# A change to a kernel

A Trainium2 kernel in raw Bass. Each change is traced through the code before it is run; then its result is given, and at the end why.

## The inputs

From the reference program:

~~~python
kernel_name = 'mk_adj_preln_d2_adj_r2_819f32'
~~~

The reference program's inputs, by name, type and shape:

~~~text
x: float32 [3327, 256]
adj: float32 [3327, 3327]
L0_gnn_W1: float32 [256, 64]
L0_gnn_W2: float32 [64, 64]
L0_gnn_W3: float32 [256, 64]
L0_gnn_U1: float32 [2, 256, 256]
L0_gnn_U2: float32 [2, 256, 256]
L0_gnn_U3: float32 [2, 256, 256]
L0_gnn_gamma: float32 [256]
L0_gnn_beta: float32 [256]
L1_gnn_weight: float32 [256, 256]
L1_gnn_bias: float32 [256]
L1_gnn_node_w: float32 [256, 1]
L1_gnn_edge_w: float32 [256, 256]
~~~

## The kernel

This version passes the check below. Parts that the changes do not touch are left out, as marked.

~~~python
from contextlib import ExitStack
import numpy as np
import concourse.bass as bass
from concourse import mybir
ALU = mybir.AluOpType
ACT = mybir.ActivationFunctionType
F32 = mybir.dt.float32
F16 = mybir.dt.float16
BF16 = mybir.dt.bfloat16
AX = mybir.AxisListType
P = 128
N = 3327
NT = -(-N // P)
NPAD = NT * P
D = 256
DA = 64
KC = D // P
HALF = NT // 2
CH = 512
NCH = -(-N // CH)
NPAIR = NT // 2
GRP = 4
# ... lines 23 to 34 stand in the diff
    def start(self, base):
        self.base, self.n = base, 0
    def link(self, ins):
        self.n += 1
        ins.then_inc(self.sem, 1)
        self.eng.wait_ge(self.sem, self.base + self.n)
def chunk_width(c):
    return min(CH, N - c * CH)
def group_blocks(q):
    return range(GRP * q, min(GRP * q + GRP, NT))
def program(nc, x, adjT, adjR, W1T, W2, W3, U1, U2, U3, gamma, beta, weight, bias, node_w, edge_w, ident_in, out):
    with ExitStack() as ctx:
        def scratch(name, shape):
            return nc.dram_tensor(name, shape, F32, kind="Internal").ap()
        h_d = scratch("h_d", (NT, P, D))
        sx_d = [scratch(f"sx{s}_d", (NT, P, D * (s + 1))) for s in range(2)]
        xa_d = [scratch(f"xa{s}_d", (NT, P, D)) for s in range(2)]
# ... lines 52 to 65 stand in the diff
        csum = sb("csum", [P, NT], F32)
        def spread(stat):
            return stat.unsqueeze(2).to_broadcast([P, NT, D])
        def normalize(own, act_in, act_out, v, sq, mean, var, root, inv, tmp):
            own.link(nc.vector.tensor_reduce(mean[:], v[:], AX.X, ALU.add))
            own.link(nc.vector.tensor_scalar(mean[:], mean[:], 1.0 / D, None, ALU.mult))
            nc.vector.tensor_tensor(v[:], v[:], spread(mean[:]), ALU.subtract).then_inc(act_in, 1)
            own.eng.wait_ge(act_in, 1)
            own.eng.wait_ge(act_out, 1)
# ... lines 75 to 89 left out
        with ExitStack() as l0:
            sb0 = sb_in(l0)
            qs = sb0("qs", [P, NPAD], F16)
            kh2 = sb0("kh2", [P, NPAD], F16)
            kl2 = sb0("kl2", [P, NPAD], F16)
            wq2 = sb0("wq2", [P, KC, P], F32)
# ... lines 96 to 116 stand in the diff
            hth = sb1("hth", [P, KC, NPAD], F16)
            htl = sb1("htl", [P, KC, NPAD], F16)
            sup = sb1("sup", [P, NT, 2 * D], F16)
            natt = sb1("natt", [P, NT], F32)
            phase_mid(nc, sem, psum, sb_in, locals())
# ... lines 122 to 133 stand in the diff
        w2 = sb("w2", [DA, DA], F32)
        sq = sb("sq", [P, NT, D], F32)
        mean, var, root, inv, tmp = (sb(n, [P, NT], F32) for n in ("mean0", "var0", "root0", "inv0", "tmp0"))
        loaded, consts, own_dve = sem("h_loaded"), sem("h_consts"), sem("h_own_dve")
        var_ready, root_ready = sem("h_var_ready"), sem("h_root_ready")
        h_ready, h_stored = sem("h_ready"), sem("h_stored")
        w12_done, w12_ready = sem("h_w12_done"), sem("h_w12_ready")
        xt_done, xt_ready = sem("h_xt_done"), sem("h_xt_ready")
        qk_done, q_high, k_high, qk_taken = sem("h_qk_done"), sem("h_q_high"), sem("h_k_high"), sem("h_qk_taken")
        block = c.enter_context(nc.Block())
        @block.sync
        def _(sp):
            sp.dma_start(xs[:], x).then_inc(loaded, 16)
            sp.dma_start(ident[:], ident_in).then_inc(loaded, 16)
# ... lines 148 to 150 left out
                sp.dma_start(wk2[:, :, half * DA:(half + 1) * DA],
                             W3.rearrange("(c p) n -> p c n", p=P)).then_inc(loaded, 16)
# ... lines 153 to 184 stand in the diff
                    dve.wait_ge(q_high, t + 1)
                    own.link(nc.vector.tensor_tensor(qs[DA:P, cols], psum[3][DA:P, 0:P], q16[DA:P, 0, :], ALU.subtract))
                    nc.vector.tensor_copy(qs[0:DA, cols], q16[0:DA, 0, :]).then_inc(qk_taken, 1)
        @block.scalar
        def _(act):
            act.wait_ge(w12_done, 1)
            for half in range(2):
                nc.scalar.activation(wq2[:, :, half * DA:(half + 1) * DA],
                                     psum[0][:, 0:KC * DA].rearrange("p (c n) -> p c n", c=KC), ACT.Copy).then_inc(w12_ready, 1)
            env["square_and_root"](act, var_ready, root_ready, xs, sq, var, root)
            act.sem_inc(qk_taken, 1)
# ... lines 196 to 202 stand in the diff
                    act.wait_ge(qk_taken, 1 + t)
                    nc.scalar.activation(q16[:, 0, :], psum[3][:, 0:P], ACT.Copy).then_inc(q_high, 1)
        @block.tensor
        def _(pe):
            pe.wait_ge(loaded, 96)
            for k in range(KC):
                last = nc.tensor.matmul(psum[0][:, k * DA:(k + 1) * DA], w1t[:, k * P:(k + 1) * P], w2[:], start=True, stop=True)
# ... lines 210 to 222 stand in the diff
                    for w, bank in ((wk2, 2), (wq2, 3)):
# ... lines 224 to 456 stand in the diff
        sb = sb_in(c)
# ... lines 458 to 464 stand in the diff
        loaded, own_dve, own_sp = sem("b_loaded"), sem("b_own_dve"), sem("b_scales")
        t_in = [sem("b_tin0"), sem("b_tin1")]
        xt_done, xt_ready = sem("b_xt_done"), sem("b_xt_ready")
        qk_done, q_high, k_high, uz_done, z_ready, z_stored = (sem("b_" + n) for n in (
# ... lines 469 to 471 left out
        def _(sp):
# ... lines 473 to 475 left out
            with sp.Fori(0, NPAIR) as m:
                for u in range(2):
                    t = 2 * m + u
                    sp.wait_ge(z_ready, 1 + 2 * m)
                    for n, dram in enumerate((sx_d[0], xa_d[0], h_d)):
                        sp.dma_start(tin[:, u, n, :], dram[bass.ds(t, 1)].rearrange("a p d -> p (a d)")).then_inc(t_in[u], 16)
        @block.vector
        def _(dve):
            own = Own(dve, own_dve)
            own.link(nc.vector.tensor_scalar(csum[:], csum[:], 1.0, None, ALU.add))
            own.link(nc.vector.tensor_scalar(csum[:], csum[:], 1e-12, None, ALU.max))
# ... lines 487 to 493 stand in the diff
                    own.start(5 + PER * t)
# ... lines 495 to 507 stand in the diff
                    nc.vector.tensor_tensor(qs[DA:P, cols], psum[3][DA:P, 0:P], q16[DA:P, :], ALU.subtract)
                    nc.vector.tensor_copy(qs[0:DA, cols], q16[0:DA, :])
# ... lines 510 to 514 left out
                    nc.vector.scalar_tensor_tensor(out=z[:, u], in0=psum[4][:, D:2 * D], scalar=cinv[:, t1], in1=z[:, u],
                                                   op0=ALU.mult, op1=ALU.add).then_inc(z_ready, 1)
# ... lines 517 to 532 left out
        def _(pe):
# ... lines 534 to 537 left out
            with pe.Fori(0, NPAIR) as m:
                for u in range(2):
# ... lines 540 to 542 left out
                    for n in range(2):
                        for k in range(KC):
                            b = n * KC + k
                            last = nc.tensor.transpose(psum[1][:, b * P:(b + 1) * P], tin[:, u, n, k * P:(k + 1) * P], ident[:])
# ... lines 547 to 549 left out
                    for w, bank in ((wk2, 2), (wq2, 3)):
                        for k in range(KC):
                            last = nc.tensor.matmul(psum[bank][:, 0:P], w[:, k, :], xT[:, u, KC + k, :], start=(k == 0), stop=(k == KC - 1))
# ... lines 553 to 555 left out
                    for k in range(KC):
                        last = nc.tensor.matmul(psum[5][:, 0:D], xT[:, u, KC + k, :], u3[:, k, :], start=(k == 0), stop=(k == KC - 1))
                    last.then_inc(uz_done, 1)
def flat(ap):
    return ap.rearrange("p a d -> p (a d)")
def phase_mid(nc, sem, psum, sb_in, env):
    U1, U2, U3 = env["U1"], env["U2"], env["U3"]
    ident, z_d, x1_d = env["ident"], env["z_d"], env["x1_d"]
    sx_d, xa_d, rinv, cinv = (env[n] for n in ("sx_d", "xa_d", "rinv", "cinv"))
    hth, htl, sup, natt = (env[n] for n in ("hth", "htl", "sup", "natt"))
    with ExitStack() as c:
        sb = sb_in(c)
# ... lines 568 to 577 left out
        tin = sb("m_tin", [P, 2, 4, D], F32)
# ... lines 579 to 584 left out
        loaded, own_dve = sem("m_loaded"), sem("m_own_dve")
        t_in = [sem("m_tin0"), sem("m_tin1")]
        xt_done, xt_ready, uz_done, y_ready = (sem("m_" + n) for n in ("xt_done", "xt_ready", "uz_done", "y_ready"))
# ... lines 588 to 731 left out
    ident, adjR, x1_d, out = env["ident"], env["adjR"], env["x1_d"], env["out"]
    hth, htl, sup, natt = (env[n] for n in ("hth", "htl", "sup", "natt"))
    psL, psT, psA = psum[0:2], psum[2:4], psum[4:6]
    with ExitStack() as c:
        sb = sb_in(c)
# ... lines 737 to 740 left out
        wh = sb("e_wh", [P, 2, CH], F16)
        wl = sb("e_wl", [P, 2, CH], F16)
        xr = sb("e_xr", [P, 2, D], F32)
        bias = sb("e_bias", [P, D], F32)
        o = sb("e_out", [P, 2, D], F32)
        mx = sb("e_mx", [P, 2, NCH], F32)
        nb, den, fac = (sb("e_" + n, [P, 2], F32) for n in ("nb", "den", "fac"))
        S = {n: sem("e_" + n) for n in (
            "bias_in", "adj_in0", "adj_in1", "xr_in0", "xr_in1", "lg_done", "lg_free", "nb_ready", "exp_done", "w_ready",
            "tr_done", "hi_done", "lo_done", "ax_done", "out_ready", "out_stored0", "out_stored1", "own_dve", "zero", "pen_ready")}
# ... lines 751 to 789 left out
                    nc.gpsimd.tensor_tensor(em[:, u], em[:, u], adj[:, u], ALU.mult).then_inc(S["w_ready"], 1)
        @block.scalar
        def _(act):
            def exps(t, par):
                act.wait_ge(S["nb_ready"], t + 1)
                act.wait_ge(S["out_ready"], t + 1)
                nc.scalar.activation(em[:, par, 0:N], em[:, par, 0:N], ACT.Exp, bias=nb[:, par:par + 1],
                                     accum_out=den[:, par:par + 1]).then_inc(S["exp_done"], 1)
            def body(t, m, par, last):
                if not last:
                    exps(t + 1, 1 - par)
                for q in range(NGRP):
                    g = NGRP * t + q
                    b = (NGRP * par + q) % 2
                    w = P * len(group_blocks(q))
                    act.wait_ge(S["tr_done"], g + 1)
                    act.wait_ge(S["ax_done"], g + 1)
                    nc.scalar.activation(wh[:, b, 0:w], psT[b][:, 0:w], ACT.Copy).then_inc(S["hi_done"], 1)
# ... lines 808 to 820 left out
            def take(t, par):
                for ch in range(NCH):
                    b = (NCH * par + ch) % 2
                    w = chunk_width(ch)
                    dve.wait_ge(S["lg_done"], NCH * t + ch + 1)
                    nc.vector.tensor_scalar(em[:, par, ch * CH:ch * CH + w], psL[b][:, 0:w], 1.0, None, ALU.mult, ALU.max,
                                            accum_out=mx[:, par, ch:ch + 1]).then_inc(S["lg_free"], 1)
                dve.wait_ge(S["lg_free"], 2 + NCH * (t + 1))
                nc.vector.tensor_reduce(nb[:, par:par + 1], mx[:, par], AX.X, ALU.max, negate=True).then_inc(S["nb_ready"], 1)
            def body(t, m, par, last):
                own.start(1 + PER * t)
                if not last:
                    take(t + 1, 1 - par)
                for q in range(NGRP):
                    b = (NGRP * par + q) % 2
                    w = P * len(group_blocks(q))
                    dve.wait_ge(S["hi_done"], NGRP * t + q + 1)
                    nc.vector.tensor_tensor(wl[:, b, 0:w], psT[b][:, 0:w], wh[:, b, 0:w], ALU.subtract).then_inc(S["lo_done"], 1)
                if not isinstance(t, int):
                    penalty(t + 2, par, m + 1)
                own.link(nc.vector.reciprocal(fac[:, par:par + 1], den[:, par:par + 1]))
                own.link(nc.vector.tensor_tensor(fac[:, par:par + 1], fac[:, par:par + 1], natt[:, bass.ds(t, 1)], ALU.mult))
                dve.wait_ge(S[f"xr_in{par}"], 16 * m + 16)
                own.link(nc.vector.tensor_tensor(xr[:, par], xr[:, par], bias[:], ALU.add))
                dve.wait_ge(S[f"out_stored{par}"], 16 + 16 * m)
                dve.wait_ge(S["ax_done"], 2 + NGRP * (t + 1))
                nc.vector.scalar_tensor_tensor(out=o[:, par], in0=psA[par][:, 0:D], scalar=fac[:, par:par + 1], in1=xr[:, par],
                                               op0=ALU.mult, op1=ALU.add).then_inc(S["out_ready"], 1)
# ... lines 849 to 932 left out
~~~

## The check

Each version is built for the chip and then run in the instruction-level simulator with its race detector on. The run must end, and the outputs must be finite and agree with the reference within bounds. A version can fail by a data race, a semaphore race, a deadlock, NaN or inf, wrong values, a read of memory that it has not written, or a refusal by the build. The simulator fills memory that was never written with NaN and refuses most reads of bytes that still belong to an earlier tile. The race detector takes semaphore waits and drains, with what follows from them, as order. Queue order serves between TensorE's matmuls and transposes, except in the row-tile case below; on another engine it does not order a compute instruction's write after an earlier compute instruction's read, whatever the distance. It also counts as data races, when nothing orders them, two engines on one PSUM bank and 32-partition quadrant, reads included; two matmuls from different row tiles of one tiling mode into one bank and quadrant; and two Pool instructions in which different Q7 cores both read or both write the same 16 partitions, the cores being counted from each operand's start partition. A wait on an engine's compute instruction covers its earlier compute instructions. Most reads of SBUF or PSUM bytes last written under another tensor's name are refused, padding included.

## Change 1, to the kernel above

~~~diff
--- before.py
+++ after.py
@@ -23,12 +23,15 @@
 NGRP = -(-NT // GRP)
 EPS = 1e-5
 P_NUC = 0.9
-LN_PSCALE = 10 * float(np.log(2.0))
 NEG_BIG = -9000000000000000.0
 BISECT = 19
 LOG_STEP = 8.0
 LEAST = 0.9 * (1 - P_NUC) / N
-HROW = 2 * D + 2
+HROW = D + 1
+TRIPLES = -(-NT // 3)
+BEATS = 2 * BISECT + 2
+PIECES = (0, 7, 14, 20, 26)
+NPIECE = len(PIECES) - 1
 class Own:
     def __init__(self, eng, sem):
         self.eng, self.sem, self.base, self.n = eng, sem, 0, 0
@@ -52,14 +55,12 @@
         z_d = scratch("z_d", (NT, P, D))
         x1_d = scratch("x1_d", (P, NT, D))
         psum = [ctx.enter_context(nc.psum_tensor(f"bank{b}", [P, CH], F32)) for b in range(8)]
-        psL, psT, psA, psS = psum[0:2], psum[2:4], psum[4:6], psum[6:8]
         def sb_in(stack):
             return lambda name, shape, dt: stack.enter_context(nc.sbuf_tensor(name, shape, dt))
         def sem(name):
             return ctx.enter_context(nc.semaphore(name))
         sb = sb_in(ctx)
         ident = sb("ident", [P, P], F32)
-        identh = sb("identh", [P, P], F16)
         rinv = sb("rinv", [P, NT], F32)
         cinv = sb("cinv", [P, NT], F32)
         rsum = sb("rsum", [P, NT], F32)
@@ -96,21 +97,16 @@
             wk2 = sb0("wk2", [P, KC, P], F32)
             with ExitStack() as s0:
                 sbs = sb_in(s0)
-                hb = sbs("hb", [P, NT, HROW], F16)
+                hb = sbs("hb", [P, NT, HROW], F32)
                 phase_h(nc, sem, psum, sb_in, locals())
-                layer_step(nc, sem, psL, psT, psA, psS, sb_in, 0, qs, kh2, kl2, adjT, identh, ident,
-                           lambda j: hb[:, j, 0:D], lambda j: hb[:, j, D + 2:HROW],
-                           lambda j: hb[:, j, 0:D + 1], lambda j: hb[:, j, D + 2:HROW],
+                layer_step(nc, sem, psum, sb_in, 0, qs, kh2, kl2, adjT, ident, hb, hb,
                            sx_d[0], xa_d[0], rsum, csum)
             with ExitStack() as s1:
                 sbs = sb_in(s1)
-                x2h = sbs("x2h", [P, NT, 2 * D], F16)
-                x2l = sbs("x2l", [P, NT, 2 * D], F16)
-                xab = sbs("xab", [P, NT, 2 * D], F16)
+                x2 = sbs("x2", [P, NT, 2 * D], F32)
+                xab = sbs("xab", [P, NT, D], F32)
                 phase_between(nc, sem, psum, sb_in, locals())
-                layer_step(nc, sem, psL, psT, psA, psS, sb_in, 1, qs, kh2, kl2, adjT, identh, ident,
-                           lambda j: xab[:, j, 0:D], lambda j: xab[:, j, D:2 * D],
-                           lambda j: x2h[:, j, :], lambda j: x2l[:, j, :],
+                layer_step(nc, sem, psum, sb_in, 1, qs, kh2, kl2, adjT, ident, x2, xab,
                            sx_d[1], xa_d[1], rsum, csum)
         with ExitStack() as l1:
             sb1 = sb_in(l1)
@@ -122,12 +118,11 @@
             phase_edges(nc, sem, psum, sb_in, locals())
 def phase_h(nc, sem, psum, sb_in, env):
     x, W1T, W2, W3, ident_in = env["x"], env["W1T"], env["W2"], env["W3"], env["ident_in"]
-    ident, identh, hb, h_d = env["ident"], env["identh"], env["hb"], env["h_d"]
+    ident, hb, h_d = env["ident"], env["hb"], env["h_d"]
     qs, kh2, kl2, wq2, wk2 = (env[n] for n in ("qs", "kh2", "kl2", "wq2", "wk2"))
     with ExitStack() as c:
         sb = sb_in(c)
         xs = sb("xs", [P, NT, D], F32)
-        hrow = sb("hrow", [P, 2, D], F32)
         xT = sb("xT", [P, 2, KC, P], F32)
         q16 = sb("q16", [P, 2, P], F16)
         w1t = sb("w1t", [DA, D], F32)
@@ -153,32 +148,22 @@
             with sp.Fori(0, NPAIR) as m:
                 for u in range(2):
                     sp.wait_ge(h_ready, 2 * m + u + 1)
-                    sp.dma_start(h_d[bass.ds(2 * m + u, 1)].rearrange("a p d -> p (a d)"), hrow[:, u, :]).then_inc(h_stored, 16)
-            sp.wait_ge(h_stored, 16 + 16 * NT)
+                    sp.dma_start(h_d[bass.ds(2 * m + u, 1)].rearrange("a p d -> p (a d)"), flat(hb[:, bass.ds(2 * m + u, 1), 0:D])).then_inc(h_stored, 16)
+            sp.wait_ge(h_stored, 16 * NT)
         @block.vector
         def _(dve):
             own = Own(dve, own_dve)
             dve.wait_ge(loaded, 96)
-            nc.vector.tensor_copy(identh[:], ident[:]).then_inc(consts, 1)
-            nc.vector.memset(hb[:, :, D:D + 2], 1.0).then_inc(consts, 1)
+            nc.vector.memset(hb[:, :, D:HROW], 1.0).then_inc(consts, 1)
             env["normalize"](own, var_ready, root_ready, xs, sq, mean, var, root, inv, tmp)
             base = own.n
-            PER = 3
-            dve.sem_inc(h_stored, 16)
-            dve.sem_inc(xt_done, 1)
+            PER = 1
             with dve.Fori(0, NPAIR) as m:
                 for u in range(2):
                     t = 2 * m + u
                     own.start(base + PER * t)
-                    row = hrow[:, u, :]
-                    dve.wait_ge(h_stored, 16 + 32 * m)
-                    dve.wait_ge(xt_done, 1 + 2 * m)
-                    ins = nc.vector.tensor_scalar(row, flat(xs[:, bass.ds(t, 1), :]), 0.0, None, ALU.max)
-                    ins.then_inc(h_ready, 1)
-                    dve.wait_ge(h_ready, t + 1)
-                    own.link(nc.vector.tensor_copy(hb[:, bass.ds(t, 1), 0:D].rearrange("p a d -> p (a d)"), row))
-                    own.link(nc.vector.tensor_tensor(hb[:, bass.ds(t, 1), D + 2:HROW].rearrange("p a d -> p (a d)"), row,
-                                                     hb[:, bass.ds(t, 1), 0:D].rearrange("p a d -> p (a d)"), ALU.subtract))
+                    nc.vector.tensor_scalar(flat(hb[:, bass.ds(t, 1), 0:D]), flat(xs[:, bass.ds(t, 1), :]), 0.0, None,
+                                            ALU.max).then_inc(h_ready, 1)
                     cols = bass.ds(t * P, P)
                     dve.wait_ge(k_high, t + 1)
                     nc.vector.tensor_tensor(kl2[:, cols], psum[2][:, 0:P], kh2[:, cols], ALU.subtract)
@@ -196,7 +181,7 @@
             with act.Fori(0, NPAIR) as m:
                 for u in range(2):
                     t = 2 * m + u
-                    act.wait_ge(xt_done, 1 + t + 1)
+                    act.wait_ge(xt_done, t + 1)
                     nc.scalar.activation(xT[:, u], psum[1][:, 0:D].rearrange("p (c n) -> p c n", c=KC), ACT.Copy).then_inc(xt_ready, 1)
                     act.wait_ge(qk_done, t + 1)
                     nc.scalar.activation(kh2[:, bass.ds(t * P, P)], psum[2][:, 0:P], ACT.Copy).then_inc(k_high, 1)
@@ -210,13 +195,13 @@
             last.then_inc(w12_done, 1)
             pe.wait_ge(w12_ready, 2)
             pe.sem_inc(xt_ready, 1)
-            with pe.Fori(0, NPAIR) as m:
+            for m in range(NPAIR):
                 for u in range(2):
                     t = 2 * m + u
                     pe.wait_ge(h_ready, t + 1)
                     pe.wait_ge(xt_ready, 1 + t)
                     for k in range(KC):
-                        last = nc.tensor.transpose(psum[1][:, k * P:(k + 1) * P], hrow[:, u, k * P:(k + 1) * P], ident[:])
+                        last = nc.tensor.transpose(psum[1][:, k * P:(k + 1) * P], hb[:, t, k * P:(k + 1) * P], ident[:])
                     last.then_inc(xt_done, 1)
                     pe.wait_ge(xt_ready, 1 + t + 1)
                     pe.wait_ge(qk_taken, 1 + t)
@@ -224,233 +209,313 @@
                         for k in range(KC):
                             last = nc.tensor.matmul(psum[bank][:, 0:P], w[:, k, :], xT[:, u, k, :], start=(k == 0), stop=(k == KC - 1))
                     last.then_inc(qk_done, 1)
-def layer_step(nc, sem, psL, psT, psA, psS, sb_in, s, qs, kh2, kl2, adjT, identh, ident,
-               a_high, a_low, s_high, s_low, sx_d, xa_d, rsum, csum):
+def due(b, start, stop, count):
+    def before(x):
+        return min(max(x - start, 0), stop - start) * count // (stop - start)
+    return range(before(b), before(b + 1))
+def roles(g):
+    return [r for r in (0, 1, 2) if 3 * g + r < NT]
+def load_order(g):
+    return [r for r in (2, 0, 1) if r in roles(g)]
+def home(g, r):
+    return 3 * (g % 2) + (r + g // 2) % 3
+def layer_step(nc, sem, psum, sb_in, s, qs, kh2, kl2, adjT, ident, s_op, a_op, sx_d, xa_d, rsum, csum):
     SW = D * (s + 1)
+    SN = SW + (1 - s)
     tag = f"s{s}_"
+    NSLAB = 2 if s else 4
+    psL, psT, psA, psS = psum[0:2], psum[2:4], psum[4:6], psum[6:8]
+    LOADS = [(g, r) for g in range(TRIPLES) for r in load_order(g)]
+    DONE = [(g, r) for g in range(TRIPLES) for r in roles(g)]
     with ExitStack() as c:
         sb = sb_in(c)
-        rows = sb(tag + "rows", [P, 4, NPAD], F32)
-        dump = sb(tag + "dump", [P, NPAD], BF16)
-        slab = sb(tag + "slab", [P, 2, HALF, P], F32)
-        sh = sb(tag + "sh", [P, 2, HALF, P], F16)
-        sl = sb(tag + "sl", [P, 2, HALF, P], F16)
-        wh = sb(tag + "wh", [P, 2, CH], F16)
-        wl = sb(tag + "wl", [P, 2, CH], F16)
-        sx_out = sb(tag + "sx_out", [P, 2, SW], F32)
+        rows = sb(tag + "rows", [P, 6, NPAD], F32)
+        dump = sb(tag + "dump", [P, N], BF16)
+        adump = sb(tag + "adump", [P, N], BF16)
+        slab = sb(tag + "slab", [P, NSLAB, 7, P], F32)
+        wT = sb(tag + "wT", [P, 2, CH], F32)
+        sx_out = sb(tag + "sx_out", [P, SW], F32)
         xa_out = sb(tag + "xa_out", [P, 2, D], F32)
-        mx = sb(tag + "mx", [P, 2, 2, NCH], F32)
-        nb = sb(tag + "nb", [P, 2, 2], F32)
-        Z = sb(tag + "Z", [P, 2, 2], F32)
-        target, low, mid, mass, above, kept, rk = (
-            sb(tag + n, [P, 2], F32) for n in ("target", "low", "mid", "mass", "above", "kept", "rk"))
+        mx = sb(tag + "mx", [P, 6, NCH], F32)
+        nb, Z, target, low, mid, hit, mass, kept, rk = (
+            sb(tag + n, [P, 6], F32) for n in ("nb", "Z", "target", "low", "mid", "hit", "mass", "kept", "rk"))
+        cnt, gap, tot = (sb(tag + n, [P, 2], F32) for n in ("cnt", "gap", "tot"))
         if s == 0:
             colacc = sb("colacc", [P, NT, P], F32)
         S = {n: sem(tag + n) for n in (
-            "lg_done", "lg_free", "nb_ready", "exp_done", "w_ready", "rk_ready", "tr_done", "hi_done", "lo_done",
-            "ax_done", "acc_free", "xa_stored", "slab_in0", "slab_in1", "sh_done", "sl_done", "half_used",
-            "sa_free", "sx_stored", "own_dve", "own_pool", "rows_zero")}
-        def pairs(eng, body):
-            with eng.Fori(0, (NPAIR - 1) // 2) as m:
-                body(2 * m, 0, False)
-                body(2 * m + 1, 1, False)
-            body(NPAIR - 1, 0, True)
+            "lg_done", "lg_free", "nb_ready", "exp_done", "w_ready", "rk_ready", "tr_done", "ev_done", "ax_done",
+            "acc_free", "slab_used", "sa_free", "sx_stored", "col_done", "rows_zero", "tot_ready", "a_eval", "csum_done")}
+        xa_stored = [sem(f"{tag}xa_stored{i}") for i in range(2)]
+        slab_in = [sem(f"{tag}slab_in{i}") for i in range(NSLAB)]
+        mass_done = [sem(f"{tag}mass{r}") for r in range(2)]
+        mid_ready, low_ready, hit_ready = ([sem(f"{tag}{n}{r}") for r in range(3)] for n in ("mid", "low", "hit"))
+        def st(t, g, r):
+            k = 3 * (g % 2) + r
+            return t[:, k:k + 1]
+        def row(g, r):
+            return rows[:, home(g, r), 0:N]
         block = c.enter_context(nc.Block())
         @block.sync
         def _(sp):
-            with sp.Fori(0, NT) as t:
-                for f in range(2):
-                    sp.wait_ge(S["sl_done"], 2 * t + f + 1)
+            for i in range(NPIECE * NT):
+                t, p = divmod(i, NPIECE)
+                n = PIECES[p + 1] - PIECES[p]
+                if i >= NSLAB:
+                    sp.wait_ge(S["slab_used"], i - NSLAB + 1)
                     if s == 0:
-                        sp.wait_ge(S["own_pool"], 2 * t + f + 1)
-                    sp.dma_start(slab[:, f], adjT[bass.ds(t, 1), :, f * HALF:(f + 1) * HALF, :].rearrange(
-                        "a p j i -> p (a j) i")).then_inc(S[f"slab_in{f}"], 16)
+                        sp.wait_ge(S["col_done"], i - NSLAB + 2)
+                sp.dma_start(slab[:, i % NSLAB, 0:n, :], adjT[t, :, PIECES[p]:PIECES[p + 1], :]).then_inc(slab_in[i % NSLAB], 16)
         @block.gpsimd
         def _(pool):
-            own = Own(pool, S["own_pool"])
+            def begin(g, r):
+                pool.wait_ge(S["exp_done"], LOADS.index((g, r)) + 1)
+                sign = -1.0 if r == 2 else 1.0
+                nc.gpsimd.tensor_scalar(st(target, g, r), st(Z, g, r), P_NUC, None, ALU.mult).then_inc(low_ready[r], 1)
+                nc.gpsimd.tensor_scalar(st(low, g, r), st(Z, g, r), sign * LEAST, None, ALU.mult).then_inc(low_ready[r], 1)
+                nc.gpsimd.tensor_scalar(st(mid, g, r), st(Z, g, r), sign * LEAST * 2.0 ** LOG_STEP, None, ALU.mult).then_inc(mid_ready[r], 1)
+            def decide(g, it, r):
+                n = BISECT * g + it
+                keep = ALU.max
+                have = st(mass, g, r)
+                if r == 2:
+                    keep = ALU.min
+                    have = tot[:, 1:2]
+                    pool.wait_ge(S["a_eval"], 2 * (n + 1))
+                    pool.wait_ge(mid_ready[2], BISECT * g + it + 1)
+                    nc.gpsimd.tensor_scalar(tot[:, 0:1], cnt[:, it % 2:it % 2 + 1], float(N), st(mid, g, r), ALU.add, ALU.mult).then_inc(S["tot_ready"], 1)
+                    pool.wait_ge(S["tot_ready"], 2 * n + 1)
+                    nc.gpsimd.tensor_scalar(have, tot[:, 0:1], -0.5, gap[:, it % 2:it % 2 + 1], ALU.mult, ALU.add).then_inc(S["tot_ready"], 1)
+                    pool.wait_ge(S["tot_ready"], 2 * n + 2)
+                else:
+                    pool.wait_ge(mass_done[r], n + 1)
+                pool.wait_ge(low_ready[r], (BISECT + 2) * g + it + 2)
+                pool.wait_ge(mid_ready[r], BISECT * g + it + 1)
+                nc.gpsimd.tensor_scalar(st(hit, g, r), have, st(target, g, r), st(mid, g, r), ALU.is_ge, ALU.mult).then_inc(hit_ready[r], 1)
+                pool.wait_ge(hit_ready[r], n + 1)
+                if it + 1 < BISECT:
+                    nc.gpsimd.tensor_scalar(st(mid, g, r), st(hit, g, r), st(low, g, r), 2.0 ** (LOG_STEP / 2 ** (it + 1)),
+                                            keep, ALU.mult).then_inc(mid_ready[r], 1)
+                if r == 2 and it + 1 == BISECT:
+                    nc.gpsimd.tensor_scalar(st(low, g, r), st(hit, g, r), st(low, g, r), -1.0, keep, ALU.mult).then_inc(low_ready[r], 1)
+                else:
+                    nc.gpsimd.tensor_scalar(st(low, g, r), st(hit, g, r), st(low, g, r), None, keep).then_inc(low_ready[r], 1)
+            def column_sums(i):
+                p = i % NPIECE
+                part = colacc[:, PIECES[p]:PIECES[p + 1], :]
+                pool.wait_ge(slab_in[i % NSLAB], 16 * (i // NSLAB + 1))
+                pool.wait_ge(S["col_done"], max(i - NPIECE, 0) + 1 + (i >= NPIECE))
+                nc.gpsimd.tensor_tensor(part, part, slab[:, i % NSLAB, 0:PIECES[p + 1] - PIECES[p], :], ALU.add).then_inc(S["col_done"], 1)
             if s == 0:
-                nc.gpsimd.memset(colacc[:], 0.0).then_inc(S["own_pool"], 2)
-            with pool.Fori(0, NT) as t:
-                for f in range(2):
-                    h = 2 * t + f
-                    pool.wait_ge(S["sh_done"], h + 1)
-                    pool.wait_ge(S["half_used"], h + 1)
-                    if s == 0:
-                        pool.wait_ge(S["own_pool"], 2 + h)
-                        nc.gpsimd.tensor_tensor(colacc[:, f * HALF:(f + 1) * HALF, :], colacc[:, f * HALF:(f + 1) * HALF, :],
-                                                slab[:, f], ALU.add).then_inc(S["own_pool"], 1)
-                    nc.gpsimd.tensor_tensor(sl[:, f], slab[:, f], sh[:, f], ALU.subtract).then_inc(S["sl_done"], 1)
+                nc.gpsimd.memset(colacc[:], 0.0).then_inc(S["col_done"], 1)
+            for r in load_order(0):
+                begin(0, r)
+            for g in range(TRIPLES):
+                for it in range(BISECT):
+                    for r in roles(g):
+                        decide(g, it, r)
+                        if s == 0 and r < 2:
+                            for i in due(2 * it + r, 4, 2 * BISECT, NPIECE * len(roles(g))):
+                                column_sums(3 * NPIECE * g + i)
+                for r in load_order(g + 1):
+                    begin(g + 1, r)
         @block.scalar
         def _(act):
+            def exponent(l):
+                g, r = LOADS[l]
+                act.wait_ge(S["nb_ready"], l + 1)
+                nc.scalar.activation(row(g, r), row(g, r), ACT.Exp, bias=st(nb, g, r),
+                                     accum_out=st(Z, g, r)).then_inc(S["exp_done"], 1)
+            def evacuate(n):
+                w = P * len(group_blocks(n % NGRP))
+                act.wait_ge(S["tr_done"], n + 1)
+                if n >= 2:
+                    act.wait_ge(S["ax_done"], n - 1)
+                nc.scalar.activation(wT[:, n % 2, 0:w], psT[n % 2][:, 0:w], ACT.Copy).then_inc(S["ev_done"], 1)
+            def attended(f):
+                act.wait_ge(S["ax_done"], NGRP * (f + 1))
+                act.wait_ge(S["rk_ready"], f + 1)
+                if f >= 2:
+                    act.wait_ge(xa_stored[f % 2], 16 * (f // 2))
+                nc.scalar.activation(xa_out[:, f % 2], psA[f % 2][:, 0:D], ACT.Copy, scale=rk[:, f % 6:f % 6 + 1]).then_inc(S["acc_free"], 1)
+                act.wait_ge(S["acc_free"], f + 1)
+                g, r = DONE[f]
+                act.dma_start(xa_d[3 * g + r], xa_out[:, f % 2]).then_inc(xa_stored[f % 2], 16)
+            def swept(t):
+                act.wait_ge(S["slab_used"], NPIECE * (t + 1))
+                if t >= 1:
+                    act.wait_ge(S["sx_stored"], 16 * t)
+                if s == 0:
+                    nc.scalar.activation(rsum[:, t:t + 1], psS[t % 2][:, D:D + 1], ACT.Copy)
+                nc.scalar.activation(sx_out[:], psS[t % 2][:, 0:SW], ACT.Copy).then_inc(S["sa_free"], 1)
+                act.wait_ge(S["sa_free"], t + 1)
+                act.dma_start(sx_d[t], sx_out[:]).then_inc(S["sx_stored"], 16)
+            def fill(g, b):
+                if g >= 1:
+                    quads = NGRP * len(roles(g - 1))
+                    for n in due(b, 1, 1 + quads, quads):
+                        evacuate(3 * NGRP * (g - 1) + n)
+                    for n in due(b, 3, 3 + quads, quads):
+                        if n % NGRP == NGRP - 1:
+                            attended(3 * (g - 1) + n // NGRP)
+                    if b == 2:
+                        swept(3 * (g - 1) + len(roles(g - 1)) - 1)
+                for k in due(b, 12, 32, 2):
+                    if g < TRIPLES and k < len(roles(g)) - 1:
+                        swept(3 * g + k)
+                if g + 1 < TRIPLES:
+                    when = (20, 29, 37)[-len(roles(g + 1)):]
+                    if b in when:
+                        exponent(3 * (g + 1) + when.index(b))
             act.wait_ge(S["rows_zero"], 1)
-            def exps(kk, par):
-                act.wait_ge(S["nb_ready"], kk + 1)
-                for u in range(2):
-                    r = rows[:, 2 * par + u, 0:N]
-                    nc.scalar.activation(r, r, ACT.Exp, bias=nb[:, par, u:u + 1],
-                                         accum_out=Z[:, par, u:u + 1]).then_inc(S["exp_done"], 1)
-            def body(k, par, last):
-                if not last:
-                    exps(k + 1, 1 - par)
-                for u in range(2):
-                    for f in range(2):
-                        h = 4 * k + 2 * u + f
-                        act.wait_ge(S[f"slab_in{f}"], 16 * (2 * k + u + 1))
-                        act.wait_ge(S["half_used"], h + 1)
-                        nc.scalar.activation(sh[:, f], slab[:, f], ACT.Copy).then_inc(S["sh_done"], 1)
-                    t = 2 * k + u
-                    act.wait_ge(S["half_used"], 2 + 2 * (t + 1))
-                    act.wait_ge(S["sx_stored"], 16 + 16 * t)
-                    if s == 0:
-                        nc.scalar.activation(rsum[:, bass.ds(t, 1)], psS[u][:, D:D + 1], ACT.Copy)
-                    nc.scalar.activation(sx_out[:, u], psS[u][:, 0:SW], ACT.Copy).then_inc(S["sa_free"], 1)
-                    act.wait_ge(S["sa_free"], 2 + t + 1)
-                    act.dma_start(sx_d[bass.ds(t, 1)].rearrange("a p d -> p (a d)"), sx_out[:, u]).then_inc(S["sx_stored"], 16)
-                for u in range(2):
-                    for q in range(NGRP):
-                        g = NGRP * u + q
-                        w = P * len(group_blocks(q))
-                        act.wait_ge(S["tr_done"], 2 * NGRP * k + g + 1)
-                        act.wait_ge(S["ax_done"], 2 * NGRP * k + g + 1)
-                        nc.scalar.activation(wh[:, g % 2, 0:w], psT[g % 2][:, 0:w], ACT.Copy).then_inc(S["hi_done"], 1)
-                    t = 2 * k + u
-                    act.wait_ge(S["ax_done"], 2 + NGRP * (t + 1))
-                    act.wait_ge(S["rk_ready"], k + 1)
-                    act.wait_ge(S["xa_stored"], 16 + 16 * t)
-                    nc.scalar.activation(xa_out[:, u], psA[u][:, 0:D], ACT.Copy, scale=rk[:, u:u + 1]).then_inc(S["acc_free"], 1)
-                    act.wait_ge(S["acc_free"], 2 + t + 1)
-                    act.dma_start(xa_d[bass.ds(t, 1)].rearrange("a p d -> p (a d)"), xa_out[:, u]).then_inc(S["xa_stored"], 16)
-            act.sem_inc(S["sx_stored"], 16)
-            act.sem_inc(S["xa_stored"], 16)
-            exps(0, 0)
-            pairs(act, body)
-            act.wait_ge(S["sx_stored"], 16 + 16 * NT)
-            act.wait_ge(S["xa_stored"], 16 + 16 * NT)
+            for l in range(3):
+                exponent(l)
+            for g in range(TRIPLES):
+                for it in range(BISECT):
+                    c1 = slice(it % 2, it % 2 + 1)
+                    n = BISECT * g + it
+                    if 2 in roles(g):
+                        act.wait_ge(mid_ready[2], n + 1)
+                        nc.scalar.activation(adump[:], row(g, 2), ACT.Sign, bias=st(mid, g, 2), accum_out=cnt[:, c1]).then_inc(S["a_eval"], 1)
+                    fill(g, 2 * it)
+                    if 2 in roles(g):
+                        act.wait_ge(S["a_eval"], 2 * n + 1)
+                        nc.scalar.activation(adump[:], row(g, 2), ACT.Relu, bias=st(mid, g, 2), accum_out=gap[:, c1]).then_inc(S["a_eval"], 1)
+                    fill(g, 2 * it + 1)
+            for b in range(BEATS):
+                fill(TRIPLES, b)
+            act.wait_ge(S["sx_stored"], 16 * NT)
+            for i in range(2):
+                act.wait_ge(xa_stored[i], 16 * (NT // 2))
         @block.vector
         def _(dve):
-            own = Own(dve, S["own_dve"])
+            def take(n):
+                l, ch = divmod(n, NCH)
+                g, r = LOADS[l]
+                w = chunk_width(ch)
+                if ch == 0 and g >= 2:
+                    old = next(q for q in roles(g - 2) if home(g - 2, q) == home(g, r))
+                    dve.wait_ge(S["tr_done"], NGRP * (3 * (g - 2) + old + 1))
+                dve.wait_ge(S["lg_done"], n + 1)
+                nc.vector.tensor_scalar(rows[:, home(g, r), ch * CH:ch * CH + w], psL[n % 2][:, 0:w], 1.0, None, ALU.mult, ALU.max,
+                                        accum_out=mx[:, home(g, r), ch:ch + 1]).then_inc(S["lg_free"], 1)
+            def highest(l):
+                g, r = LOADS[l]
+                dve.wait_ge(S["lg_free"], NCH * (l + 1))
+                nc.vector.tensor_reduce(st(nb, g, r), mx[:, home(g, r)], AX.X, ALU.max, negate=True).then_inc(S["nb_ready"], 1)
+            def evaluate(g, it, r):
+                n = BISECT * g + it
+                dve.wait_ge(mid_ready[r], n + 1)
+                if n + r >= 1:
+                    dve.wait_ge(mass_done[1 - r], n + r)
+                nc.vector.scalar_tensor_tensor(out=dump[:], in0=row(g, r), scalar=st(mid, g, r), in1=row(g, r),
+                                               op0=ALU.is_gt, op1=ALU.mult, accum_out=st(mass, g, r)).then_inc(mass_done[r], 1)
+            def cut(g, r):
+                f = 3 * g + r
+                dve.wait_ge(low_ready[r], (BISECT + 2) * (g + 1))
+                nc.vector.scalar_tensor_tensor(out=row(g, r), in0=row(g, r), scalar=st(low, g, r), in1=row(g, r),
+                                               op0=ALU.is_gt if r < 2 else ALU.is_ge, op1=ALU.mult,
+                                               accum_out=kept[:, f % 6:f % 6 + 1]).then_inc(S["w_ready"], 1)
+            def scale(f):
+                dve.wait_ge(S["w_ready"], f + 1)
+                if f >= 6:
+                    dve.wait_ge(S["acc_free"], f - 5)
+                nc.vector.reciprocal(rk[:, f % 6:f % 6 + 1], kept[:, f % 6:f % 6 + 1]).then_inc(S["rk_ready"], 1)
             nc.vector.memset(rows[:, :, N:NPAD], 0.0).then_inc(S["rows_zero"], 1)
-            def take_logits(kk, par):
-                for u in range(2):
-                    for ch in range(NCH):
-                        g = NCH * u + ch
-                        w = chunk_width(ch)
-                        dve.wait_ge(S["lg_done"], 2 * NCH * kk + g + 1)
-                        nc.vector.tensor_scalar(rows[:, 2 * par + u, ch * CH:ch * CH + w], psL[g % 2][:, 0:w], 1.0, None,
-                                                ALU.mult, ALU.max, accum_out=mx[:, par, u, ch:ch + 1]).then_inc(S["lg_free"], 1)
-                dve.wait_ge(S["lg_free"], 2 + 2 * NCH * (kk + 1))
-                own.link(nc.vector.tensor_reduce(nb[:, par], mx[:, par], AX.X, ALU.max, negate=True))
-                nc.vector.tensor_scalar(nb[:, par], nb[:, par], LN_PSCALE, None, ALU.add).then_inc(S["nb_ready"], 1)
-            def body(k, par, last):
-                own.start(FIRST + PER * k)
-                if not last:
-                    take_logits(k + 1, 1 - par)
-                dve.wait_ge(S["exp_done"], 2 * (k + 1))
-                own.link(nc.vector.tensor_scalar(target[:], Z[:, par], P_NUC, None, ALU.mult))
-                own.link(nc.vector.tensor_scalar(low[:], Z[:, par], LEAST, None, ALU.mult))
+            for n in range(3 * NCH):
+                take(n)
+                if n % NCH == NCH - 1:
+                    highest(n // NCH)
+            for g in range(TRIPLES):
                 for it in range(BISECT):
-                    own.link(nc.vector.tensor_scalar(mid[:], low[:], 2.0 ** (LOG_STEP / 2 ** it), None, ALU.mult))
-                    for u in range(2):
-                        r = rows[:, 2 * par + u, 0:N]
-                        own.link(nc.vector.scalar_tensor_tensor(out=dump[:, 0:N], in0=r, scalar=mid[:, u:u + 1], in1=r,
-                                                                op0=ALU.is_gt, op1=ALU.mult, accum_out=mass[:, u:u + 1]))
-                    own.link(nc.vector.tensor_tensor(above[:], mass[:], target[:], ALU.is_ge))
-                    own.link(nc.vector.tensor_tensor(above[:], above[:], mid[:], ALU.mult))
-                    own.link(nc.vector.tensor_tensor(low[:], low[:], above[:], ALU.max))
-                for u in range(2):
-                    r = rows[:, 2 * par + u, 0:N]
-                    nc.vector.scalar_tensor_tensor(out=r, in0=r, scalar=low[:, u:u + 1], in1=r,
-                                                   op0=ALU.is_gt, op1=ALU.mult, accum_out=kept[:, u:u + 1]).then_inc(S["w_ready"], 1)
-                dve.wait_ge(S["w_ready"], 2 * (k + 1))
-                dve.wait_ge(S["acc_free"], 2 + 2 * k)
-                nc.vector.reciprocal(rk[:], kept[:]).then_inc(S["rk_ready"], 1)
-                for g in range(2 * NGRP):
-                    w = P * len(group_blocks(g % NGRP))
-                    dve.wait_ge(S["hi_done"], 2 * NGRP * k + g + 1)
-                    nc.vector.tensor_tensor(wl[:, g % 2, 0:w], psT[g % 2][:, 0:w], wh[:, g % 2, 0:w],
-                                            ALU.subtract).then_inc(S["lo_done"], 1)
-                if not last:
-                    assert own.n == PER, own.n
-            FIRST, PER = 1, 1 + 2 + 6 * BISECT
-            own.start(0)
-            take_logits(0, 0)
-            pairs(dve, body)
+                    for r in range(2):
+                        b = 2 * it + r
+                        evaluate(g, it, r)
+                        if g >= 1 and b == 2:
+                            cut(g - 1, 2)
+                        if g >= 1 and b == 3:
+                            for q in roles(g - 1):
+                                scale(3 * (g - 1) + q)
+                        if g + 1 < TRIPLES:
+                            loads = len(roles(g + 1))
+                            start = 35 - 9 * loads
+                            for n in due(b - 1, start, 35, NCH * loads):
+                                if n % NCH == NCH - 1:
+                                    highest(3 * (g + 1) + n // NCH)
+                            for n in due(b, start, 35, NCH * loads):
+                                take(3 * NCH * (g + 1) + n)
+                for r in range(2):
+                    cut(g, r)
+            for q in roles(TRIPLES - 1):
+                scale(3 * (TRIPLES - 1) + q)
             if s == 0:
-                dve.wait_ge(S["own_pool"], 1 + 2 * NT)
-                own.start(FIRST + PER * (NPAIR - 1) + own.n)
-                own.link(nc.vector.tensor_reduce(csum[:], colacc[:], AX.X, ALU.add))
+                dve.wait_ge(S["col_done"], 1 + NPIECE * NT)
+                nc.vector.tensor_reduce(csum[:], colacc[:], AX.X, ALU.add).then_inc(S["csum_done"], 1)
+                dve.wait_ge(S["csum_done"], 1)
         @block.tensor
         def _(pe):
+            def logits(n):
+                l, ch = divmod(n, NCH)
+                g, r = LOADS[l]
+                t = 3 * g + r
+                w = chunk_width(ch)
+                if n >= 2:
+                    pe.wait_ge(S["lg_free"], n - 1)
+                cols = slice(ch * CH, ch * CH + w)
+                lhs = qs[:, t * P:(t + 1) * P]
+                nc.tensor.matmul(psL[n % 2][:, 0:w], lhs, kh2[:, cols], start=True, stop=False)
+                nc.tensor.matmul(psL[n % 2][:, 0:w], lhs, kl2[:, cols], start=False, stop=True).then_inc(S["lg_done"], 1)
+            def sweep(i):
+                t, p = divmod(i, NPIECE)
+                acc = psS[t % 2][:, 0:SN]
+                if p == 0:
+                    if t >= 2:
+                        pe.wait_ge(S["sa_free"], t - 1)
+                    nc.tensor.matmul(acc, ident[:], s_op[:, t, 0:SN], start=True, stop=False)
+                pe.wait_ge(slab_in[i % NSLAB], 16 * (i // NSLAB + 1))
+                for j in range(PIECES[p], PIECES[p + 1]):
+                    ins = nc.tensor.matmul(acc, slab[:, i % NSLAB, j - PIECES[p], :], s_op[:, j, 0:SN], start=False, stop=(j == NT - 1))
+                ins.then_inc(S["slab_used"], 1)
+            def transposes(n):
+                f, q = divmod(n, NGRP)
+                g, r = DONE[f]
+                if q == 0:
+                    pe.wait_ge(S["w_ready"], f + 1)
+                if n >= 2:
+                    pe.wait_ge(S["ev_done"], n - 1)
+                for k, j in enumerate(group_blocks(q)):
+                    ins = nc.tensor.transpose(psT[n % 2][:, k * P:(k + 1) * P], rows[:, home(g, r), j * P:(j + 1) * P], ident[:])
+                ins.then_inc(S["tr_done"], 1)
+            def attend(n):
+                f, q = divmod(n, NGRP)
+                if q == 0 and f >= 2:
+                    pe.wait_ge(S["acc_free"], f - 1)
+                pe.wait_ge(S["ev_done"], n + 1)
+                for k, j in enumerate(group_blocks(q)):
+                    ins = nc.tensor.matmul(psA[f % 2][:, 0:D], wT[:, n % 2, k * P:(k + 1) * P], a_op[:, j, 0:D],
+                                           start=(j == 0), stop=(j == NT - 1))
+                ins.then_inc(S["ax_done"], 1)
             pe.wait_ge(S["rows_zero"], 1)
-            def logits(kk):
-                for u in range(2):
-                    t = 2 * kk + u
-                    for ch in range(NCH):
-                        g = NCH * u + ch
-                        w = chunk_width(ch)
-                        pe.wait_ge(S["lg_free"], 2 * NCH * kk + g + 1)
-                        cols = slice(ch * CH, ch * CH + w)
-                        lhs = qs[:, t * P:(t + 1) * P] if isinstance(t, int) else qs[:, bass.ds(t * P, P)]
-                        nc.tensor.matmul(psL[g % 2][:, 0:w], lhs, kh2[:, cols], start=True, stop=False)
-                        nc.tensor.matmul(psL[g % 2][:, 0:w], lhs, kl2[:, cols], start=False, stop=True).then_inc(S["lg_done"], 1)
-            def sweep(k):
-                for u in range(2):
-                    t = 2 * k + u
-                    acc = psS[u]
-                    pe.wait_ge(S["sa_free"], t + 1)
-                    tt = bass.ds(t, 1)
-                    def own_row(part):
-                        ap = part(tt)
-                        return ap.rearrange("p a d -> p (a d)")
-                    nh = SW + (1 - s)
-                    nc.tensor.matmul(acc[:, 0:nh], identh[:], own_row(s_high), start=True, stop=False)
-                    nc.tensor.matmul(acc[:, 0:SW], identh[:], own_row(s_low), start=False, stop=False, skip_group_check=True)
-                    for f in range(2):
-                        h = 4 * k + 2 * u + f
-                        pe.wait_ge(S["sh_done"], h + 1)
-                        pe.wait_ge(S["sl_done"], 2 + h + 1)
-                        for jj in range(HALF):
-                            j = f * HALF + jj
-                            nc.tensor.matmul(acc[:, 0:nh], sh[:, f, jj, :], s_high(j), start=False, stop=False)
-                            nc.tensor.matmul(acc[:, 0:SW], sh[:, f, jj, :], s_low(j), start=False, stop=False, skip_group_check=True)
-                            ins = nc.tensor.matmul(acc[:, 0:nh], sl[:, f, jj, :], s_high(j), start=False, stop=(j == NT - 1))
-                        ins.then_inc(S["half_used"], 1)
-            def transposes(k, par, g):
-                u, q = divmod(g, NGRP)
-                pe.wait_ge(S["lo_done"], 2 * NGRP * k + g + 1)
-                for n, j in enumerate(group_blocks(q)):
-                    ins = nc.tensor.transpose(psT[g % 2][:, n * P:(n + 1) * P], rows[:, 2 * par + u, j * P:(j + 1) * P], ident[:])
-                ins.then_inc(S["tr_done"], 1)
-            def attend(k, g):
-                u, q = divmod(g, NGRP)
-                acc = psA[u][:, 0:D]
-                if q == 0:
-                    pe.wait_ge(S["acc_free"], 2 * k + u + 1)
-                pe.wait_ge(S["lo_done"], 2 + 2 * NGRP * k + g + 1)
-                for n, j in enumerate(group_blocks(q)):
-                    blk = slice(n * P, (n + 1) * P)
-                    nc.tensor.matmul(acc, wh[:, g % 2, blk], a_high(j), start=(j == 0), stop=False)
-                    nc.tensor.matmul(acc, wh[:, g % 2, blk], a_low(j), start=False, stop=False)
-                    ins = nc.tensor.matmul(acc, wl[:, g % 2, blk], a_high(j), start=False, stop=(j == NT - 1))
-                ins.then_inc(S["ax_done"], 1)
-            def body(k, par, last):
-                if not last:
-                    logits(k + 1)
-                sweep(k)
-                for g in range(2 * NGRP + 1):
-                    if g < 2 * NGRP:
-                        if g % NGRP == 0:
-                            pe.wait_ge(S["w_ready"], 2 * k + g // NGRP + 1)
-                        transposes(k, par, g)
+            for n in range(3 * NCH):
+                logits(n)
+            for g in range(TRIPLES + 1):
+                for b in range(BEATS):
                     if g >= 1:
-                        attend(k, g - 1)
-            for n in ("lg_free", "ax_done", "lo_done", "acc_free", "half_used", "sa_free", "sl_done"):
-                pe.sem_inc(S[n], 2)
-            logits(0)
-            pairs(pe, body)
+                        first = 3 * NGRP * (g - 1)
+                        quads = NGRP * len(roles(g - 1))
+                        for n in due(b, 0, quads, quads):
+                            transposes(first + n)
+                        for n in due(b, 1, 1 + quads, quads):
+                            attend(first + n)
+                    if g + 1 < TRIPLES:
+                        loads = len(roles(g + 1))
+                        for n in due(b, 34 - 9 * loads, 34, NCH * loads):
+                            logits(3 * NCH * (g + 1) + n)
+                    if g < TRIPLES:
+                        for i in due(b, 3, BEATS - 1, NPIECE * len(roles(g))):
+                            sweep(3 * NPIECE * g + i)
 def phase_between(nc, sem, psum, sb_in, env):
     U1, U2, U3 = env["U1"], env["U2"], env["U3"]
-    ident, x2h, x2l, xab, h_d, z_d = (env[n] for n in ("ident", "x2h", "x2l", "xab", "h_d", "z_d"))
+    ident, x2, xab, h_d, z_d = (env[n] for n in ("ident", "x2", "xab", "h_d", "z_d"))
     sx_d, xa_d, rinv, cinv, rsum, csum = (env[n] for n in ("sx_d", "xa_d", "rinv", "cinv", "rsum", "csum"))
     qs, kh2, kl2, wq2, wk2 = (env[n] for n in ("qs", "kh2", "kl2", "wq2", "wk2"))
     with ExitStack() as c:
@@ -458,7 +523,6 @@
         u12 = sb("b_u12", [P, KC, 2 * D], F32)
         u3 = sb("b_u3", [P, KC, D], F32)
         tin = sb("b_tin", [P, 2, 3, D], F32)
-        x2 = sb("b_x2", [P, 2, D], F32)
         xT = sb("b_xT", [P, 2, 2 * KC, P], F32)
         q16 = sb("b_q16", [P, P], F16)
         z = sb("b_z", [P, 2, D], F32)
@@ -487,7 +551,7 @@
             own.link(nc.vector.reciprocal(cinv[:], csum[:]))
             own.link(nc.vector.tensor_scalar(rsum[:], rsum[:], 1e-12, None, ALU.max))
             own.link(nc.vector.reciprocal(rinv[:], rsum[:]))
-            PER = 8
+            PER = 5
             with dve.Fori(0, NPAIR) as m:
                 for u in range(2):
                     t = 2 * m + u
@@ -495,13 +559,9 @@
                     t1 = bass.ds(t, 1)
                     cols = bass.ds(t * P, P)
                     dve.wait_ge(t_in[u], 48 * (m + 1))
-                    own.link(nc.vector.tensor_scalar(x2[:, 0], tin[:, u, 0], rinv[:, t1], None, ALU.mult))
-                    own.link(nc.vector.tensor_scalar(x2[:, 1], tin[:, u, 0], cinv[:, t1], None, ALU.mult))
-                    x2f = x2[:].rearrange("p a d -> p (a d)")
-                    own.link(nc.vector.tensor_copy(flat(x2h[:, t1, :]), x2f))
-                    own.link(nc.vector.tensor_tensor(flat(x2l[:, t1, :]), x2f, flat(x2h[:, t1, :]), ALU.subtract))
-                    own.link(nc.vector.tensor_copy(flat(xab[:, t1, 0:D]), tin[:, u, 1]))
-                    own.link(nc.vector.tensor_tensor(flat(xab[:, t1, D:2 * D]), tin[:, u, 1], flat(xab[:, t1, 0:D]), ALU.subtract))
+                    own.link(nc.vector.tensor_scalar(flat(x2[:, t1, 0:D]), tin[:, u, 0], rinv[:, t1], None, ALU.mult))
+                    own.link(nc.vector.tensor_scalar(flat(x2[:, t1, D:2 * D]), tin[:, u, 0], cinv[:, t1], None, ALU.mult))
+                    own.link(nc.vector.tensor_copy(flat(xab[:, t1, :]), tin[:, u, 1]))
                     dve.wait_ge(k_high, t + 1)
                     nc.vector.tensor_tensor(kl2[:, cols], psum[2][:, 0:P], kh2[:, cols], ALU.subtract)
                     dve.wait_ge(q_high, t + 1)
~~~

### Trace

1. The hunks, in the diff's order.
 - Constants: `LN_PSCALE` goes, `HROW = D + 1 = 257`; new `TRIPLES = 9`, `BEATS = 40`, `PIECES`, `NPIECE = 4`.
 - Setup: `identh` goes; `hb`, `x2`, `xab` become F32; the `layer_step` calls change.
 - `phase_h`: `hrow` goes and `hb` feeds the DMA and the transposes. `h_stored`, `xt_done`, `consts`, `PER` are renumbered. The PE loop is unrolled.
 - `layer_step`: rewritten. Rows go in triples, Pool does the bisection scalars, ACT evaluates role 2, and fp32 replaces the high/low split. All eight banks and a new semaphore set are used.
 - `phase_between`: `x2` is the outer tensor and `PER` goes 8 to 5.

2. `phase_h` counts. `h_ready` rises once per t. SP stores after `2*m+u+1` and ends at `h_stored >= 16*NT` = 416, which is 26 DMAs of 16. DVE no longer adds 16, and the printed waits drop it too. `xt_done` is raised once per t and ACT waits `t + 1`. `PER = 1` matches the one remaining `own.link` in the loop. Each `hb` row is written once, so the removed overwrite guards have nothing left to guard. `psum[1]` is still guarded by `xt_ready >= 1 + t`. No printed line waits on `consts`. The ones column 256 is disjoint from `0:D`.

3. Space for s = 1, in bytes per partition. `ident` 512 and four stats 416 make 928; `qs`, `kh2`, `kl2` 19968; `wq2`, `wk2` 2048. That is 22944. `x2` 53248 and `xab` 26624 bring 102816. `rows` 6*3328*4 = 79872: 182688. `dump` and `adump` 13308: 195996. `slab` 7168: 203164. `wT` 4096: 207260. `sx_out` 2048 and `xa_out` 2048: 211356. `mx` 168, nine of 24, three of 8: 211764. The Trainium skill's SBUF page gives about 208 KiB usable, 212992. Rounding the small tensors to 32 bytes adds about 270. It fits, narrowly. The s = 0 call is near 178000.

4. Do the homes match the loads? Groups 0 to 7 hold three roles and group 8 holds 0 and 1 (t = 24, 25). For g = 2, r = 2: `home` = 0 + (2+1)%3 = 0, held before by (0,0), so `take` waits `tr_done >= 7`. Then r = 0 goes to home 1, held by (0,1), and waits 14. The PE transposes of group g-2 run in beats 0 to 20 of loop g-1, and the takes start at beat 9 when group g has three roles. The waits match the order.

5. PSUM rings. `logits(n)` waits `lg_free >= n - 1`, so take n-2 has left the bank. `transposes(n)` waits `ev_done >= n - 1`; `evacuate(n)` waits `ax_done >= n - 1`, which also frees `wT[n % 2]`. `attend` waits `acc_free >= f - 1`. `sweep` waits `sa_free >= t - 1`. Each is the same bank two uses back. A 512-column fp32 accumulator fills one bank exactly, and each group has its bank alone.

6. Slab ring. Total pieces 104. SP waits `slab_used >= i - NSLAB + 1` and, for s = 0, `col_done >= i - 4 + 2`, which is memset plus sums 0..i-4. `column_sums(i)` waits the sum four earlier on the same piece. DVE's final `1 + NPIECE * NT` = 105 agrees. Each slab slot has its own semaphore, so two loads in flight do not mix.

7. Can the beats lock? For g = 0, load 0 of group 1 has its seventh take at beat 16 and `highest` at 17; ACT's `exponent` is at beat 20. DVE at iteration 9 needs only Pool's decisions of iteration 8, which need ACT beats earlier than 20. ACT's `swept(3*g)` falls at beat 21, after the PE's fourth piece at beat 14; the third sweep needs it near beat 27. In group 8 `when` is (29, 37) and `swept(25)` comes at beat 2 of the tail. `xa_stored` ends at 16*13 on each parity. No cycle appears.

8. Pool counts. `low_ready[r]` gets 2 in `begin` and 19 in `decide`, 21 per group; `cut` waits `(BISECT + 2) * (g + 1)`. `mid_ready[r]` gets 1 + 18 = 19. `hit_ready` and `mass_done` get 19. `decide(0, 0, 0)` waits mass 1, low 2, mid 1: all reachable. The role 2 arithmetic: `mid` is minus the threshold, `have` = 0.5*(cnt+N)*threshold + gap, the mass above. The final `-1.0` restores the sign. Values hold.

9. ACT scratch reuse. `adump` is rewritten by Relu after `a_eval >= 2*n + 1`, and by the next Sign after `mid_ready[2]`, which Pool raises after `a_eval >= 2*(n+1)`. `cnt` slot 0 is used at it = 18 and again at it = 0 of the next group; that second write waits the `mid_ready` from `begin(g+1, 2)`, queued after the last decision's reads. Closed.

10. DVE reuse. `dump` is written by every `evaluate`; `mass_done[1 - r] >= n + r` covers the previous writer. `mass` is rewritten only after `mid_ready`, which follows Pool's read. `cut` on role 2 waits `low_ready`, which follows ACT's reads.

11. Pool neighbours inside `decide`, with g = 0, it = 0, r = 0. After `pool.wait_ge(hit_ready[r], n + 1)` there are two instructions:
 `tensor_scalar(st(mid, g, r), st(hit, g, r), st(low, g, r), 2.0 ** ...)` reads column 0 of `low` as its scalar.
 `tensor_scalar(st(low, g, r), st(hit, g, r), st(low, g, r), None, keep)` writes the same column of `low`.
 Is the write ordered after the first one's read? The first raises `mid_ready[0]` to 2, but Pool next waits for that count only in the following iteration. The wait before the pair names `hit_ready`, raised by an older instruction. No drain lies between them.

12. Could another wait cover that pair? The `low_ready >= (BISECT + 2) * g + it + 2` wait and the `mid_ready` wait stand before the hit instruction, hence before both. The branch `if it + 1 < BISECT` is taken for it = 0 to 17, so the pair recurs for every role, with `min` for role 2. Only it = 18 lacks it. The check says that off TensorE queue order does not order a write after an earlier read. The GPSIMD page of the Trainium skill warns that completion does not hold back the next Pool instruction. Both instructions touch the same 4 bytes in each partition, so the read and the write overlap. The suspicion stands.

13. Other Pool reuse: `hit` is rewritten after `low_ready` of the previous iteration, which covers both its readers. `mid` is rewritten after `hit_ready`, which covers its reader. `tot` is guarded by `tot_ready`. Only `low` is left open.

14. `phase_between`: links are three for `x2` and `xab`, leaving two unseen, as 8 - 6 = 2; `PER = 5` agrees. Columns of `x2` and `xab` are written once per t.

15. Weighing: space is tight but fits, the counts and beats close, and the arithmetic holds. The write of `low` straight after the `mid` instruction's read of it has no order on any schedule, beginning in the first decision. The forecast is a data race on Pool.

Verdict before the run: it fails with a data race (chance of passing: 23 in 100).

### Result

The version passed the check. It also gave the right result on a Trainium2 chip.

## Why change 1 passed

A near version failed with a semaphore race:

~~~text
SemaphoreRace: Activation (I-5696) waits for semaphore $125 s0_xa_stored >= 16, which can be met by Activation (I-5615) (incremented it to 16) and also by Activation (I-5655) (incremented it to 32): on hardware the wait may pass after either.
~~~

From that version to this one (the hunks that bear on the fault; 3 others are left out):

~~~diff
--- before.py
+++ after.py
@@ -245,5 +245,6 @@
         S = {n: sem(tag + n) for n in (
             "lg_done", "lg_free", "nb_ready", "exp_done", "w_ready", "rk_ready", "tr_done", "ev_done", "ax_done",
-            "acc_free", "xa_stored", "slab_used", "sa_free", "sx_stored", "col_done", "rows_zero", "tot_ready", "a_eval", "csum_done")}
+            "acc_free", "slab_used", "sa_free", "sx_stored", "col_done", "rows_zero", "tot_ready", "a_eval", "csum_done")}
+        xa_stored = [sem(f"{tag}xa_stored{i}") for i in range(2)]
         slab_in = [sem(f"{tag}slab_in{i}") for i in range(NSLAB)]
         mass_done = [sem(f"{tag}mass{r}") for r in range(2)]
@@ -335,9 +336,9 @@
                 act.wait_ge(S["rk_ready"], f + 1)
                 if f >= 2:
-                    act.wait_ge(S["xa_stored"], 16 * (f - 1))
+                    act.wait_ge(xa_stored[f % 2], 16 * (f // 2))
                 nc.scalar.activation(xa_out[:, f % 2], psA[f % 2][:, 0:D], ACT.Copy, scale=rk[:, f % 6:f % 6 + 1]).then_inc(S["acc_free"], 1)
                 act.wait_ge(S["acc_free"], f + 1)
                 g, r = DONE[f]
-                act.dma_start(xa_d[3 * g + r], xa_out[:, f % 2]).then_inc(S["xa_stored"], 16)
+                act.dma_start(xa_d[3 * g + r], xa_out[:, f % 2]).then_inc(xa_stored[f % 2], 16)
             def swept(t):
                 act.wait_ge(S["slab_used"], NPIECE * (t + 1))
@@ -384,5 +385,6 @@
                 fill(TRIPLES, b)
             act.wait_ge(S["sx_stored"], 16 * NT)
-            act.wait_ge(S["xa_stored"], 16 * NT)
+            for i in range(2):
+                act.wait_ge(xa_stored[i], 16 * (NT // 2))
         @block.vector
         def _(dve):
~~~

The easiest place to break was `xa_out`, two buffers stored by DMAs that overlap. In the near version all those stores raised one semaphore, and from `f = 2` the wait was `16 * (f - 1)`. At `f = 2` that asks for 16 with the stores of `f = 0` and `f = 1` both issued. The message names that wait, I-5696, and two increments, I-5615 to 16 and I-5655 to 32; they are likely those stores. The DMA page states the rule: with two DMAs on one semaphore, early increments of one can fill the count of the other, and its advice is one semaphore per in-flight slot.

Here `xa_stored[f % 2]` counts one buffer. `act.wait_ge(xa_stored[f % 2], 16 * (f // 2))` asks 16 at `f = 2`, when only the store of `f = 0` has been issued on that semaphore. It ends at 16 * 13 = 208 per parity. `sx_stored` may stay single because `swept` waits `16 * t` before each new store.

The `low` pair on Pool also holds. By the GPSIMD page a core starts instruction N+1 after finishing its share of N, and both instructions use the same column and partitions. The check's wording on a write after a read would suggest a race; the run reported none, and why the detector accepts the pair is not printed.

The trace in hindsight. Step 11 only raised the question; steps 12, 13 ("Only `low` is left open") and 15 led to the wrong forecast. They took `st(low, g, r)`, read by the `mid` instruction and written by the next, as unordered. Step 12 cited the GPSIMD warning but dropped its condition: stale reads concern partitions that a different core wrote. On the chip, by that page, each core finishes its own share first, and every operand here is a `[P, 1]` column from the same start partition, so no core touches another's bytes. That was readable before the run, although the check's stated rule pointed the other way.

The real risk got half a line in step 7, which checked only the final count of `xa_stored`; step 6 had applied the right reasoning, but only to the slabs.

In step 7 the statement about iteration 9 is true but one iteration later than the case at hand, and the beat 27 is off. `highest` of the first load at beat 17 is in iteration 8, so it needs decisions of iteration 7. The third sweep starts at beat 29, not near 27. Neither changes that step's conclusion.

To carry over. When stores from alternating buffers overlap, check that each increment a wait does not count is ordered after the wait or after the increments it counts; here one semaphore per buffer ensures that. Before calling back-to-back Pool instructions a hazard on the chip, check whether different Q7 cores touch the same partitions.
